# A change to a kernel

A Trainium2 kernel in raw Bass. Each change is traced through the code before it is run; then its result is given, and at the end why.

## The inputs

The reference program's inputs, by name, type and shape:

~~~text
L0_attn_x: float32 [4, 1024, 256]
L0_attn_w_attn: float32 [256, 768]
L0_attn_w_proj: float32 [256, 256]
L0_ffn_wqkv: float32 [2, 256, 1536]
L0_ffn_q_scale: float32 [2, 64]
L0_ffn_k_scale: float32 [2, 64]
L0_ffn_wo: float32 [2, 512, 256]
L0_ffn_ln_g: float32 [2, 256]
L0_ffn_ln_b: float32 [2, 256]
L0_ffn_w1: float32 [2, 256, 1364]
L0_ffn_b1: float32 [2, 1364]
L0_ffn_w2: float32 [2, 682, 256]
L0_ffn_b2: float32 [2, 256]
L1_attn_Wq: float32 [256, 256]
L1_attn_bq: float32 [256]
L1_attn_Wk: float32 [256, 256]
L1_attn_bk: float32 [256]
L1_attn_Wv: float32 [256, 256]
L1_attn_bv: float32 [256]
L1_attn_Wu: float32 [256, 256]
L1_attn_bu: float32 [256]
L1_attn_Wo: float32 [256, 256]
L1_attn_bo: float32 [256]
L1_attn_ln_w: float32 [256]
L1_attn_ln_b: float32 [256]
L1_ffn_W1: float32 [1024, 256]
L1_ffn_b1: float32 [1024]
L1_ffn_W2: float32 [256, 1024]
L1_ffn_b2: float32 [256]
~~~

## The kernel

This version passes the check below. Parts that the changes do not touch are left out, as marked.

~~~python
from contextlib import ExitStack
import numpy as np
import concourse.bass as bass
from concourse import mybir
F32 = mybir.dt.float32
F32R = mybir.dt.float32r
BF16 = mybir.dt.bfloat16
ALU = mybir.AluOpType
ACT = mybir.ActivationFunctionType
AX = mybir.AxisListType
P = 128
B, N, D = 4, 1024, 256
# ... lines 13 to 15 left out
DEPTH = 2
NRUN = 2 * DEPTH
# ... lines 18 to 24 left out
U = 4
NIT = NT // U
GRP = NIT
SCALE = 8.0
BIG = 3.0e38
# ... lines 30 to 38 left out
LAST0 = (CH - 1) * GRP * NRUN
OFF = 16
PAIRS = [(0, 4), (1, 5), (2, 6), (3, 7)]
NG = len(PAIRS)
def shape_constants():
# ... lines 44 to 64 left out
    masks = np.where(np.concatenate([window(none), window(prv)], 1), 0, BIG).astype(f)
# ... lines 66 to 73 left out
    return {"c_rot": np.ascontiguousarray(rot.reshape(P, -1)), "c_mask": masks, "c_misc": misc}
MI, MC, MB, MD, MK = 0, P, 2 * P, 2 * P + 4 * VA, 3 * P + 4 * VA
MISC = MK + NT
def build(nc, a, out):
    ctx = ExitStack()
    with ctx:
# ... lines 80 to 86 left out
        x_v = a["L0_attn_x"].rearrange("b (t p) c -> p (b t) c", p=P)
        out_v = out.rearrange("b (t p) c -> p (b t) c", p=P)
        bank = [ctx.enter_context(nc.psum_tensor(f"bank{i}", [P, 512], F32)) for i in range(8)]
        X = sb("X", [P, NT, D])
# ... lines 91 to 100 left out
        masks = sb("masks", [P, 4 * P])
        masksel = masks[:, :].rearrange("p (i k) -> p i k", i=2)
        mask1 = masks[:, 2 * P:4 * P]
# ... lines 104 to 121 left out
        s_raw, s_raw2, s_small = sem("raw"), sem("raw2"), sem("small")
# ... lines 123 to 221 left out
        s_x = [sem(f"s_x{i}") for i in range(2)]
# ... lines 223 to 229 left out
        s_dvAG, s_plRV, s_dvXN, s_peTR, s_acHI, s_dvLO = sem("s_dvAG"), sem("s_plRV"), sem("s_dvXN"), sem("s_peTR"), sem("s_acHI"), sem("s_dvLO")
# ... lines 231 to 245 left out
        everything = [s_prepV, *s_x, s_raw, s_lndvST, s_lndvAG, s_lnplRV, s_lndvXN, s_lnsST, s_prepA, s_prepB, s_small, s_raw2,
# ... lines 247 to 249 left out
                      s_acOT, s_dvOT, s_peWO, s_dvY, s_plM0, s_dvST, s_dvAG, s_plRV, s_dvXN, s_peTR, s_acHI, s_dvLO,
# ... lines 251 to 254 left out
                      z_dvYS, z_dvYA, z_plYR, z_dvYN, z_peTK, z_acTK, z_peYB, g_peKV, g_dvKV,
                      g_acK, g_peKK, g_dvC, g_peQ, g_acQ, g_peO, g_dvS2, g_dvA2, g_acO, g_plR2, g_peU, g_dvO, g_plO,
                      g_dvU, g_plBO]
        def tensor_program(e):
            prep = {'raw': 0, 'raw2': 0, 'small': 0, 'A': 0, 'B': 0, 'V': 0, 'P': 0}
            need = {}
            cnt = {}
            def inside(T):
                return not isinstance(T, int) or 0 <= T < NT
            def loop(n, body):
                with e.Fori(0, n) as i:
                    body(i)
            def three(o, lh, ll, rh, rl, start, stop):
# ... lines 268 to 274 stand in the diff
            e.wait_ge(s_prepV, prep['V'] + OFF)
            def loads_A(l):
                prep['raw'] += 16
                prep['raw2'] += 16
                prep['small'] += 16
                for i, name in enumerate(('L0_ffn_q_scale', 'L0_ffn_k_scale')):
                    prep['small'] += 16
                prep['B'] += 6
            def prep_A():
                need.update(prep)
                prep['A'] += 4
                prep['V'] += 2
                prep['B'] += 5
            def pass_A(run, ffn_first):
# ... lines 289 to 445 left out
                e.wait_ge(s_prepV, need['V'] + 1 + OFF)
                slot(-3, U - 3)
                e.wait_ge(s_prepV, need['V'] + 2 + OFF)
                e.wait_ge(s_prepB, need['B'] + (2 if run else 4) + OFF)
                slot(-2, U - 2)
                e.wait_ge(s_prepB, need['B'] + 5 + OFF)
# ... lines 452 to 485 left out
            def ffn(pas, cb, l0, final=False, next_loads=None, more=False, follow=None):
                ternary, joined = l0 and pas == NRUN - 1, pas == NRUN
                nch, LAG, TRAT = (CH, 2, 3) if l0 else (CF, 3, 5)
                G0 = GRP * pas
                def tr(n):
                    G = G0 + n
                    e.wait_ge(s_dvXN, U * G + U + OFF)
# ... lines 493 to 507 left out
                def piece(n, c, par):
                    ci = cb + nch * n + c
                    G = G0 + n
# ... lines 511 to 514 left out
                    if joined and isinstance(n, int) and n == 0:
# ... lines 516 to 528 left out
                def w2_(n, c, par):
                    G = G0 + n
                    acc = (bank[6], bank[7]) if l0 or par == 0 else (bank[3], bank[5])
                    e.wait_ge(s_dvHL, cb + nch * n + c + 1 + OFF)
                    last = c == nch - 1
                    if l0 and c == 0 and isinstance(n, int) and n == 0:
                        e.wait_ge(s_prepV, need['V'] + OFF)
                        e.wait_ge(s_prepB, need['B'] + OFF)
                        e.wait_ge(s_dvY, NT * (pas + 1) + OFF)
                    if joined and c == 0 and isinstance(n, int) and n == 0:
                        e.wait_ge(s_prepV, cnt['V'] + 5 + OFF)
                        e.wait_ge(s_prepB, cnt['B'] + 2 + OFF)
                    for u in range(U):
# ... lines 542 to 546 left out
                        if opens:
                            e.wait_ge(s_dvYB, U * (G - (1 if l0 or joined and isinstance(n, int) and n == 0 else 2)) + u + 2 + OFF)
                        if not l0:
# ... lines 550 to 552 left out
                            i = e.matmul(o, hidl[:, c % RING, lt], raw2_r[:, :, c * P:(c + 1) * P], start=False, stop=last, skip_group_check=True)
                        elif last:
# ... lines 555 to 560 left out
                        if last:
                            i.then_inc(s_peW2, 1)
                    if not last:
# ... lines 564 to 573 left out
                def group(n, par, pending=None):
                    first = isinstance(n, int) and n == 0
                    final_ = isinstance(n, int) and n == GRP - 1
# ... lines 577 to 597 left out
                def rest(pending=None):
                    if l0:
# ... lines 600 to 602 left out
                        need.update(prep)
# ... lines 604 to 611 left out
                    elif not more:
                        e.wait_ge(s_dvYB, U * (G0 + GRP) + OFF)
# ... lines 614 to 616 left out
            def linear_attention():
# ... lines 618 to 624 left out
                loads_A(0)
# ... lines 626 to 747 left out
            def gated_attention():
                e.wait_ge(s_raw, prep['raw'] + OFF)
                e.wait_ge(s_raw2, prep['raw2'] + OFF)
                e.wait_ge(s_small, prep['small'] + OFF)
# ... lines 752 to 831 left out
                def batch(b, last):
# ... lines 833 to 846 left out
                        if t < TB:
                            u_(b, t)
                        if 2 <= t < TB + 2:
                            pr(b, t - 2)
                loop(B - 1, lambda b: batch(b, False))
                batch(B - 1, True)
                e.wait_ge(z_dvX, NT + NT + OFF)
            loads_A(0)
            first_rest = ffn(NRUN, CH * GRP * NRUN, False)
            for c in range(2):
                for l in range(DEPTH):
                    run = DEPTH * c + l
                    more = l + 1 < DEPTH
# ... lines 860 to 865 stand in the diff
                    pass_A(run, first)
                    rest()
                if c == 0:
                    linear_attention()
            first_rest[1](lambda: last_w2[0]())
            loads_gate()
            gated_attention()
            first, rest = ffn(NRUN + 1, CH * GRP * NRUN + CF * GRP, False, True)
            first()
            rest()
        def scalar_program(e):
            prep = {'raw': 0, 'raw2': 0, 'small': 0, 'A': 0, 'B': 0, 'V': 0, 'P': 0}
            need = {}
            cnt = {}
            def inside(T):
                return not isinstance(T, int) or 0 <= T < NT
            def loop(n, body):
                with e.Fori(0, n) as i:
# ... lines 884 to 890 stand in the diff
            e.wait_ge(s_prepV, prep['V'] + OFF)
            def loads_A(l):
                prep['raw'] += 16
                prep['raw2'] += 16
                prep['small'] += 16
                for i, name in enumerate(('L0_ffn_q_scale', 'L0_ffn_k_scale')):
                    prep['small'] += 16
                prep['B'] += 6
            def prep_A():
                e.wait_ge(s_raw, prep['raw'] + OFF)
                raw3 = raw[:, :].rearrange('p (k n) -> p k n', k=KD)
                for i in (1, 0, 2):
                    w = slice(i * INNER, (i + 1) * INNER)
                    e.activation(wq_h[:, :, w], raw3[:, :, w], ACT.Copy).then_inc(s_prepA, 1)
                need.update(prep)
# ... lines 906 to 908 left out
            def wo_weights(run):
                e.wait_ge(s_raw2, need['raw2'] + OFF)
# ... lines 911 to 1013 left out
            def w1_begin():
                e.wait_ge(s_raw, prep['raw'] + OFF)
                prep['V'] += 2
                need.update(prep)
            def w1_piece(i):
                W1 = raw[:, 0:KD * 2 * HID].rearrange('p (k n) -> p k n', k=KD)
                d0, s0, n = W1_PIECES[i]
                if i == 2:
                    e.wait_ge(s_prepV, need['V'] + OFF)
# ... lines 1023 to 1025 left out
            def prep_w2(pas):
                W2 = raw2[:, 0:CH * D].rearrange('p (k n) -> p k n', k=CH)
                e.wait_ge(s_raw2, prep['raw2'] + OFF)
                e.wait_ge(s_small, prep['small'] + OFF)
                e.wait_ge(s_peWO, NT * (pas + 1) + OFF)
# ... lines 1031 to 1043 left out
            def ffn(pas, cb, l0, final=False, next_loads=None, more=False):
                ternary, joined = l0 and pas == NRUN - 1, pas == NRUN
                nch, TRAT = (CH, 3) if l0 else (CF, 5)
                G0 = GRP * pas
                def tr(n, par):
                    G = G0 + n
                    behind = ternary and isinstance(n, int) and n == GRP
# ... lines 1051 to 1057 left out
                def slot_free(n, c):
                    G = G0 + n
                    base = LAST0 + (CF - 1) * (G - GRP * NRUN)
# ... lines 1061 to 1066 left out
                def piece(n, c):
                    ci = cb + nch * n + c
                    G = G0 + n
# ... lines 1070 to 1091 left out
                def group(n, par):
                    first = isinstance(n, int) and n == 0
                    final_ = isinstance(n, int) and n == GRP - 1
# ... lines 1095 to 1109 left out
                if joined:
                    e.wait_ge(s_small, cnt['small'] + OFF)
                elif l0:
                    e.wait_ge(s_small, prep['small'] + OFF)
                if not joined:
                    tr(0, 0)
                if l0:
                    prep_w2(pas)
# ... lines 1118 to 1121 left out
                if not more and not ternary:
                    e.wait_ge(s_dvYB, U * (G0 + GRP) + OFF)
            def loads_lin():
                prep['raw'] += 32
            def linear_attention():
# ... lines 1127 to 1135 left out
                loads_A(0)
# ... lines 1137 to 1202 left out
            def gated_attention():
                e.wait_ge(s_raw, prep['raw'] + OFF)
                e.wait_ge(s_raw2, prep['raw2'] + OFF)
                e.wait_ge(s_small, prep['small'] + OFF)
# ... lines 1207 to 1238 left out
                def batch(b, last):
# ... lines 1240 to 1247 left out
                    for t in range(TB + 3):
                        if 1 <= t <= TB:
                            y_(b, t - 1)
                loop(B - 1, lambda b: batch(b, False))
                batch(B - 1, True)
                e.wait_ge(z_dvX, NT + NT + OFF)
            loads_A(0)
            for c in range(2):
                for l in range(DEPTH):
                    run = DEPTH * c + l
                    more = l + 1 < DEPTH
                    following = (lambda: loads_A(l + 1)) if more else loads_lin if c == 0 else loads_F
# ... lines 1260 to 1265 stand in the diff
                if c == 0:
                    linear_attention()
            loads_gate()
            ffn(NRUN, CH * GRP * NRUN, False)
            gated_attention()
            ffn(NRUN + 1, CH * GRP * NRUN + CF * GRP, False, True)
        def vector_program(e):
            prep = {'raw': 0, 'raw2': 0, 'small': 0, 'A': 0, 'B': 0, 'V': 0, 'P': 0}
            need = {}
            cnt = {}
            def inside(T):
                return not isinstance(T, int) or 0 <= T < NT
            def loop(n, body):
                with e.Fori(0, n) as i:
                    body(i)
            def flat(ap):
# ... lines 1282 to 1288 stand in the diff
            prep['V'] += 1
            for x in Vleft:
                for y in x:
                    i = e.memset(y[:, :], 0.0)
            i.then_inc(s_prepV, 1)
            prep['V'] += 1
            e.memset(zrow, 0.0).then_inc(s_prepV, 1)
            prep['V'] += 1
            e.wait_ge(s_prepV, prep['V'] + OFF)
            def ln_stats(n):
                r = n if isinstance(n, int) and n < 2 else 0
                if isinstance(n, int) and n < 3:
                    e.wait_ge(s_x[n % 2], 16 * (n // 2 + 1) + OFF)
                for u in range(U):
                    i = e.bn_stats(stats[r][:, u, :], tile(X, U * n + u))
                i.then_inc(s_lndvST, 1)
                e.wait_ge(s_lndvST, n + 1 + OFF)
                e.sem_inc(s_passed, 1)
                for u in range(U):
                    i = e.bn_aggr(meanvar[r][:, u, :], stats[r][:, u, :])
                i.then_inc(s_lndvAG, 1)
            def ln_norm(n):
                r = n if isinstance(n, int) and n < 2 else 0
                e.wait_ge(s_lnplRV, 2 * n + 2 + OFF)
                e.sem_inc(s_passed, 1)
                for u in range(U):
                    e.tensor_scalar(tile(Y, U * n + u), tile(X, U * n + u), meanvar[r][:, u, 0:1], rstd[r][:, u:u + 1], ALU.subtract, ALU.mult).then_inc(s_lndvXN, 1)
            def loads_A(l):
                prep['raw'] += 16
                prep['raw2'] += 16
                prep['small'] += 16
                for i, name in enumerate(('L0_ffn_q_scale', 'L0_ffn_k_scale')):
                    prep['small'] += 16
                prep['B'] += 6
            def qk_weights(i):
                raw3 = raw[:, :].rearrange('p (k n) -> p k n', k=KD)
                w = slice((1 - i) * INNER, (2 - i) * INNER)
                e.wait_ge(s_prepA, need['A'] + i + 1 + OFF)
                e.tensor_tensor(wq_l[:, :, w], raw3[:, :, w], wq_h[:, :, w].bitcast(F32), ALU.subtract).then_inc(s_prepV, 1)
            def prep_A():
                need.update(prep)
# ... lines 1330 to 1333 left out
            def ffn_source(l0, n, u):
                return HB[:, u, :] if l0 else tile(X, U * n + u)
            def ffn_stats(pas, l0, n, u0=0, u1=U):
                G = GRP * pas + n
                if l0:
                    e.wait_ge(s_sHB, 32 * (G + 1) + OFF)
                elif pas == NRUN and u0 == 0:
                    e.wait_ge(s_mdvY, 2 * n + 2 + OFF)
                    e.sem_inc(s_passed, 1)
                for u in range(u0, u1):
                    i = e.bn_stats(st[:, u, :], ffn_source(l0, n, u))
                if u1 < U:
                    return
                i.then_inc(s_dvST, 1)
                e.wait_ge(s_dvST, G + 1 + OFF)
                e.sem_inc(s_passed, 1)
                for u in range(U):
                    i = e.bn_aggr(mv[:, u, :], st[:, u, :])
                i.then_inc(s_dvAG, 1)
            def pass_A(run, finish, ffn_norm, ffn_first):
# ... lines 1354 to 1373 left out
                def rot_at(i, T):
                    pos = T - TB * (T // TB)
                    if isinstance(pos, int):
                        return rot[:, i, pos, :]
                    return flat(rot[:, i, bass.ds(nc.s_assert_within(pos, 0, TB - 1, skip_runtime_bounds_check_because='the remainder of a division by TB'), 1), :])
                def sum_(T, u, j):
# ... lines 1380 to 1382 left out
                    e.tensor_reduce(ss[:, j * HEADS:(j + 1) * HEADS], heads(half(u, j)), AX.X, ALU.add).then_inc(s_dvSS[j], 1)
# ... lines 1384 to 1421 left out
                def extra(it, u):
                    last = isinstance(it, int) and it == NIT - 1
                    if last and u == U - 1:
                        ffn_stats(run, True, 0)
                    if run == 0 and u == 1 and not (isinstance(it, int) and it > GRP - 3):
                        ln_norm(it + 2)
                    if run == 0 and u == U - 1 and not (isinstance(it, int) and it > GRP - 4):
                        ln_stats(it + 3)
# ... lines 1430 to 1448 left out
                    if inside(T + 2):
                        sum_(T + 2, (u + 2) % U, 0)
                    if inside(T + 2):
                        qk_(T + 2, (u + 2) % U, 0)
                    if inside(T - 2):
                        ot_(T - 2, (u - 2) % U)
                    if inside(T):
                        sc_(T, u, 3)
                    if inside(T):
                        sc_(T, u, 2)
                def iteration(it):
                    for u in range(U):
# ... lines 1461 to 1466 stand in the diff
                slot(-2, U - 2)
                if run == 0:
                    ln_norm(1)
                if finish:
                    finish()
# ... lines 1472 to 1477 stand in the diff
                with e.Fori(0, NIT - 2 if run else GRP - 4) as i:
                    iteration(i + 1)
                if run == 0:
                    iteration(GRP - 3)
                    iteration(GRP - 2)
                iteration(NIT - 1)
                w1_begin()
                w1_piece(0)
                slot(NT, 0)
                w1_piece(1)
                ffn_norm()
                w1_piece(2)
# ... lines 1490 to 1533 left out
            def ffn(pas, cb, l0, final=False, next_loads=None, more=False, follow=None):
                ternary = l0 and pas == NRUN - 1
                nch = CH if l0 else CF
                G0 = GRP * pas
                R = Y if l0 else X
                def norm_rows(n):
                    G = G0 + n
                    e.wait_ge(s_plRV, 2 * G + 2 + OFF)
                    e.wait_ge(s_peTR, 2 * G + OFF)
                    for u in range(U):
                        e.tensor_scalar(Xn[:, u, :], ffn_source(l0, n, u), mv[:, u, 0:1], rv[:, u:u + 1], ALU.subtract, ALU.mult).then_inc(s_dvXN, 1)
                def tr(n, par):
                    G = G0 + n
# ... lines 1547 to 1555 left out
                def slot_free(n, c):
                    G = G0 + n
                    base = LAST0 + (CF - 1) * (G - GRP * NRUN)
# ... lines 1559 to 1564 left out
                def gated_piece(n, c):
                    ci = cb + nch * n + c
                    G = G0 + n
# ... lines 1568 to 1585 left out
                def relu_piece(n, c):
                    ci = cb + nch * n + c
                    i2 = HALF * (G0 + n - GRP * NRUN) + c // 2 + 1
# ... lines 1589 to 1591 left out
                    if c % 2 == 0:
                        e.wait_ge(s_acU, ci + 1 + OFF)
                        e.tensor_copy(hi, hid[p2][:, :]).then_inc(s_xxHH, 1)
                        e.wait_ge(s_xxHH, CH * GRP * NRUN + i2 + OFF)
# ... lines 1596 to 1598 left out
                def w2_(n, par, u0, u1):
                    G = G0 + n
# ... lines 1601 to 1615 left out
                def bias_rows():
                    two = brow[:, :].unsqueeze(1).to_broadcast([P, 2, D])
                    pair = brows[:, :].rearrange('p (a c) -> p a c', a=2)
                    e.wait_ge(s_small, cnt['small'] + OFF)
# ... lines 1620 to 1622 left out
                def gated_group(n, par):
                    first = isinstance(n, int) and n == 0
                    more = not (isinstance(n, int) and n == GRP - 1)
                    for c in range(CH):
# ... lines 1627 to 1629 left out
                        if c == 0 and more:
                            ffn_stats(pas, l0, n + 1)
# ... lines 1632 to 1646 left out
                def relu_group(n, par, pending=None):
                    first = isinstance(n, int) and n == 0
                    more = not (isinstance(n, int) and n == GRP - 1)
                    for c in range(CF):
# ... lines 1651 to 1653 left out
                        if c == 0 and more:
                            ffn_stats(pas, l0, n + 1, 0, 2)
                        if c == 1 and more:
                            ffn_stats(pas, l0, n + 1, 2, U)
# ... lines 1658 to 1683 left out
                def finish():
                    w2_(GRP - 1, 1, 0, U)
                    e.wait_ge(s_dvYB, U * (G0 + GRP) + OFF)
                if l0:
                    return norm, first, rest, finish if more or ternary else None
                return (lambda: ffn_stats(pas, l0, 0)), norm, first, rest
            def loads_lin():
                prep['raw'] += 32
            def linear_attention():
# ... lines 1693 to 1702 left out
                loads_A(0)
                causal = misc[:, MC:MC + P]
                def st_(T, u):
# ... lines 1706 to 1708 left out
                    e.bn_stats(st0[:, r, :], tile(X, T)).then_inc(z_dvST, 1)
# ... lines 1710 to 1714 left out
                def nx_(T, u):
# ... lines 1716 to 1718 left out
                    e.tensor_scalar(Xn0[r][:, :], tile(X, T), mv0[:, r, 0:1], rv0[:, r:r + 1], ALU.subtract, ALU.mult).then_inc(z_dvXN, 1)
# ... lines 1720 to 1749 left out
                def pr(T, u):
                    e.wait_ge(z_pePR, T + 1 + OFF)
                    e.tensor_tensor(tile(X, T), bank[3][:, 0:D], tile(X, T), ALU.add).then_inc(z_dvX, 1)
                def ys_(T, u):
# ... lines 1754 to 1756 left out
                    e.bn_stats(stats[1][:, r, :], tile(X, T)).then_inc(z_dvYS, 1)
# ... lines 1758 to 1762 left out
                def yn_(T, u):
                    r = u % 2
                    e.wait_ge(z_plYR, 2 * T + 2 + OFF)
                    e.tensor_scalar(tile(Y, T), tile(X, T), meanvar[1][:, r, 0:1], rstd[1][:, r:r + 1], ALU.subtract, ALU.mult).then_inc(z_dvYN, 1)
# ... lines 1767 to 1820 left out
            def gated_attention():
                e.wait_ge(s_raw, prep['raw'] + OFF)
                e.wait_ge(s_raw2, prep['raw2'] + OFF)
                e.wait_ge(s_small, prep['small'] + OFF)
# ... lines 1825 to 1831 left out
                def ln1(b):
                    for t in range(TB):
                        i = e.bn_stats(st1[:, t, :], tile(X, TB * b + t))
# ... lines 1835 to 1840 left out
                def ln2(b, t):
# ... lines 1842 to 1844 left out
                    e.tensor_scalar(Xn1[t % 2][:, :], tile(X, T), mv1[:, t, 0:1], rv1[:, t:t + 1], ALU.subtract, ALU.mult).then_inc(z_dvXN, 1)
# ... lines 1846 to 1905 left out
                def pr(b, t):
# ... lines 1907 to 1911 left out
                    e.tensor_tensor(tile(X, T), o, tile(X, T), ALU.add).then_inc(z_dvX, 1)
                def batch(b, last):
# ... lines 1914 to 1923 left out
                    if not last:
# ... lines 1925 to 1940 left out
                e.wait_ge(z_dvX, NT + NT + OFF)
            loads_A(0)
            first_norm = ffn(NRUN, CH * GRP * NRUN, False)
            for c in range(2):
                for l in range(DEPTH):
                    run = DEPTH * c + l
                    more = l + 1 < DEPTH
                    following = (lambda: loads_A(l + 1)) if more else loads_lin if c == 0 else loads_F
                    if run == 0:
                        finish = None
                        ln_stats(0)
                        ln_norm(0)
# ... lines 1953 to 1960 stand in the diff
                    rest()
                    finish = next_finish
                if c == 0:
                    linear_attention()
            loads_gate()
            first_norm[3](finish)
            gated_attention()
            for step in ffn(NRUN + 1, CH * GRP * NRUN + CF * GRP, False, True):
                step()
        def gpsimd_program(e):
            prep = {'raw': 0, 'raw2': 0, 'small': 0, 'A': 0, 'B': 0, 'V': 0, 'P': 0}
            need = {}
            cnt = {}
            def inside(T):
                return not isinstance(T, int) or 0 <= T < NT
            def loop(n, body):
                with e.Fori(0, n) as i:
                    body(i)
            def flat(ap):
# ... lines 1980 to 1986 stand in the diff
                r = n if isinstance(n, int) and n < 2 else 0
                e.wait_ge(s_lndvAG, n + 1 + OFF)
                e.tensor_tensor(rstd[r][:, :], meanvar[r][:, :, 1], eps[:, 0:U], ALU.add).then_inc(s_lnplRV, 1)
                e.wait_ge(s_lnplRV, 2 * n + 1 + OFF)
                e.tensor_tensor(rstd[r][:, :], rstd[r][:, :], mhalf[:, 0:U], ALU.pow).then_inc(s_lnplRV, 1)
            def loads_A(l):
                prep['raw'] += 16
                prep['raw2'] += 16
                prep['small'] += 16
                for i, name in enumerate(('L0_ffn_q_scale', 'L0_ffn_k_scale')):
                    prep['small'] += 16
                prep['B'] += 6
# ... lines 1999 to 2008 left out
            def rotary_tables():
                e.wait_ge(s_small, prep['small'] + OFF)
# ... lines 2011 to 2016 left out
            def prep_A(run):
                need.update(prep)
# ... lines 2019 to 2025 left out
                e.wait_ge(s_prepA, need['A'] + 3 + OFF)
# ... lines 2027 to 2031 left out
                e.wait_ge(s_prepA, need['A'] + 4 + OFF)
                e.tensor_tensor(flat(wo_l[:, :, :]), raw2[:, 0:KI * D], flat(wo_h[:, :, :]).bitcast(F32), ALU.subtract).then_inc(s_prepB, 1)
            def ffn_stats(pas, l0, n):
                G = GRP * pas + n
                e.wait_ge(s_dvAG, G + 1 + OFF)
                e.tensor_tensor(rv[:, :], mv[:, :, 1], eps[:, 0:U], ALU.add).then_inc(s_plRV, 1)
                e.wait_ge(s_plRV, 2 * G + 1 + OFF)
                e.tensor_tensor(rv[:, :], rv[:, :], mhalf[:, 0:U], ALU.pow).then_inc(s_plRV, 1)
            def pass_A(run):
# ... lines 2041 to 2061 left out
                    e.wait_ge(s_dvRS[gi // 2], G + 1 + OFF)
                    pair = Pb[gi][:, :].rearrange('p (h k) -> p h k', h=2)
                    e.tensor_tensor(pair, pair, rs[:, 2 * gi:2 * gi + 2].unsqueeze(2).to_broadcast([P, 2, KW]), ALU.mult).then_inc(s_plPN[gi], 1)
                def mask_of(it):
                    e.wait_ge(s_dvMX[2], NT * run + U * it - U + 1 + OFF)
                    e.wait_ge(s_dvMX[3], NT * run + U * it - U + 1 + OFF)
                    odd = it - 2 * (it // 2)
                    if not isinstance(odd, int):
                        odd = nc.s_assert_within(odd, 0, 1, skip_runtime_bounds_check_because='the remainder of a division by two')
                    e.tensor_copy(mask0, masksel[:, bass.ds(odd, 1), :].rearrange('p a k -> p (a k)')).then_inc(s_plM0, 1)
                def extra(it, u):
                    last = isinstance(it, int) and it == NIT - 1
                    if u == 1 and (not last):
# ... lines 2075 to 2081 stand in the diff
                    if inside(T + 1):
                        pn_(T + 1, (u + 1) % U, 1)
                    if inside(T + 1):
                        pn_(T + 1, (u + 1) % U, 0)
                    if inside(T + 4):
                        add_(T + 4, (u + 4) % U, 1)
                    if inside(T + 1):
                        pn_(T + 1, (u + 1) % U, 3)
                    if inside(T + 1):
                        pn_(T + 1, (u + 1) % U, 2)
                    if inside(T + 4):
                        pow_(T + 4, (u + 4) % U)
                def iteration(it):
                    for u in range(U):
                        slot(U * it + u, u)
# ... lines 2097 to 2102 stand in the diff
                with e.Fori(0, NIT - 2 if run else GRP - 4) as i:
                    iteration(i + 1)
                if run == 0:
                    iteration(GRP - 3)
                    iteration(GRP - 2)
                iteration(NIT - 1)
                for T in range(NT, NT + 0):
                    slot(T, T % U)
                ffn_stats(run, True, 0)
                e.wait_ge(s_dvY, NT * (run + 1) + OFF)
            def loads_B(l):
                prep['raw'] += 16
                prep['raw2'] += 64
# ... lines 2116 to 2136 left out
            def ffn(pas, cb, l0, final=False, next_loads=None, more=False):
                ternary = l0 and pas == NRUN - 1
                G0 = GRP * pas
                def cut(j):
                    e.wait_ge(s_prepV, cnt['V'] + 3 + OFF)
                    e.wait_ge(s_prepP, cnt['P'] + 1 + j + OFF)
                    a_, b_ = (raw[:, bass.ds(D * j, D)], W2raw[:, :, bass.ds(P * j, P)])
                    e.tensor_scalar(tern[:, 0:D], a_, thr[:, 6:7], None, ALU.is_lt)
                    e.tensor_scalar(tern2, b_, thr[:, 7:8], None, ALU.is_lt)
                    e.tensor_scalar(a_, a_, thr[:, 4:5], None, ALU.is_gt)
                    e.tensor_scalar(b_, b_, thr[:, 5:6], None, ALU.is_gt).then_inc(s_prepB, 1)
                    e.wait_ge(s_prepB, cnt['B'] + 2 * j + 3 + OFF)
                    e.tensor_tensor(tern[:, 0:D], a_, tern[:, 0:D], ALU.subtract)
                    e.tensor_tensor(tern2, b_, tern2, ALU.subtract).then_inc(s_prepB, 1)
                def merge(n):
                    e.wait_ge(s_dvYB, U * (G0 + n + 1) + OFF)
                    v, w = (X[:, bass.ds(U * n, U), :], Y[:, bass.ds(U * n, U), :])
                    e.tensor_scalar(flat(w), flat(w), 0.5, None, ALU.mult).then_inc(s_mdvY, 1)
# ... lines 2155 to 2166 stand in the diff
                if l0:
                    prep_w1()
                    prep_w2()
                    next_loads()
                if ternary:
                    e.memset(ones[:, :], 1.0).then_inc(s_prepB, 1)
                    e.memset(bone[:, :].bitcast(F32), 1.0 / TAILG).then_inc(s_prepB, 1)
                group(0, False)
                if more:
                    rotary_tables()
                if ternary:
                    for n in range(1, GRP - 1):
                        group(n, False)
                else:
                    loop(GRP - 2, lambda i: group(i + 1, False))
# ... lines 2182 to 2187 stand in the diff
            def loads_lin():
                prep['raw'] += 32
            def linear_attention():
                e.wait_ge(s_raw, prep['raw'] + OFF)
                for i in range(2):
                    e.memset(qkp[i][:, :, :, :], 0.0).then_inc(s_prepB, 1)
                    e.memset(va[i][:, :, D0:VA], 1.0).then_inc(s_prepB, 1)
                    e.memset(va[i][:, :, VA:32], 0.0).then_inc(s_prepB, 1)
                e.memset(halves[:, :], 0.5).then_inc(s_prepB, 1)
                e.memset(ysb[:, :], 0.0).then_inc(s_prepB, 1)
                prep['A'] += 2
                prep['B'] += 8
                prep['V'] += 2
                e.wait_ge(s_prepB, prep['B'] + OFF)
                loads_A(0)
                def mg(T, u):
# ... lines 2204 to 2206 left out
                    e.tensor_tensor(tile(X, T), tile(X, T), yhalf[:, :], ALU.add).then_inc(z_plMG, 1)
# ... lines 2208 to 2219 left out
                def slot(T, u):
# ... lines 2221 to 2226 left out
                    if isinstance(T, int) and 2 <= T < 8:
                        if T == 2:
                            e.wait_ge(s_small, prep['small'] + OFF)
# ... lines 2230 to 2249 left out
            def gated_attention():
                e.wait_ge(s_raw, prep['raw'] + OFF)
                e.wait_ge(s_raw2, prep['raw2'] + OFF)
                e.wait_ge(s_small, prep['small'] + OFF)
# ... lines 2254 to 2260 left out
                def bo(b):
                    e.wait_ge(z_dvXN, NT + TB * b + TB + OFF)
                    v = X[:, bass.ds(TB * b, TB), :]
# ... lines 2264 to 2276 left out
                def batch(b, last):
                    bo(b)
                    if not last:
# ... lines 2280 to 2283 left out
                            u_(b, t)
                ln1(0)
                loop(B - 1, lambda b: batch(b, False))
                batch(B - 1, True)
                e.wait_ge(z_dvX, NT + NT + OFF)
            loads_A(0)
            for c in range(2):
                for l in range(DEPTH):
                    run = DEPTH * c + l
                    more = l + 1 < DEPTH
                    following = (lambda: loads_A(l + 1)) if more else loads_lin if c == 0 else loads_F
                    if run == 0:
# ... lines 2296 to 2305 stand in the diff
                if c == 0:
                    linear_attention()
            loads_gate()
            ffn(NRUN, CH * GRP * NRUN, False)
            gated_attention()
            ffn(NRUN + 1, CH * GRP * NRUN + CF * GRP, False, True)
        def sync_program(e):
            prep = {'raw': 0, 'raw2': 0, 'small': 0, 'A': 0, 'B': 0, 'V': 0, 'P': 0}
            need = {}
            def inside(T):
                return not isinstance(T, int) or 0 <= T < NT
            def loop(n, body):
                with e.Fori(0, n) as i:
                    body(i)
            def flat(ap):
                return ap.rearrange('p a c -> p (a c)')
# ... lines 2322 to 2328 stand in the diff
                dst = ya[bass.ds(P * T + n // 2 + 1, U * P), :].rearrange('(u p) c -> p u c', p=P)
                e.dma_start(dst, Y[:, bass.ds(T, U), P:D]).then_inc(s_lnsST, 16)
            def ln_stored(n):
                e.wait_ge(s_lnsST, 16 * (n + 1) + OFF)
            def loads_A(l):
                one = bass.ds(l, 1)
                e.dma_start(raw[:, :].rearrange('p (k n) -> p k n', k=KD), a['L0_ffn_wqkv'][one, :, :].rearrange('a (k p) n -> p (a k) n', p=P)).then_inc(s_raw, 16)
                prep['raw'] += 16
                e.dma_start(raw2[:, 0:KI * D].rearrange('p (k n) -> p k n', k=KI), a['L0_ffn_wo'][one, :, :].rearrange('a (k p) n -> p (a k) n', p=P)).then_inc(s_raw2, 16)
                prep['raw2'] += 16
                e.dma_start(rot[:, :, :, :].rearrange('p a t d -> p (a t d)'), a['c_rot']).then_inc(s_small, 16)
                prep['small'] += 16
                for i, name in enumerate(('L0_ffn_q_scale', 'L0_ffn_k_scale')):
                    e.dma_start(scales[:, i * DH:(i + 1) * DH], a[name][one, :].to_broadcast([P, DH])).then_inc(s_small, 16)
                    prep['small'] += 16
                prep['B'] += 6
            def prep_A():
                need.update(prep)
# ... lines 2347 to 2364 left out
            def ffn_load(pas, n):
                e.wait_ge(s_dvXN, U * (GRP * pas + n) + OFF)
# ... lines 2367 to 2370 left out
            def pass_A(run):
                def extra(it, u):
                    last = isinstance(it, int) and it == NIT - 1
                    if last and u == 1:
# ... lines 2375 to 2377 left out
                def vs_(T, u):
                    G = NT * run + T
                    e.wait_ge(s_pePV[1], G + OFF)
                    e.wait_ge(s_acV, NT * run + (min(T + 2, NT) if isinstance(T, int) else T + 2) + OFF)
# ... lines 2382 to 2392 left out
                def iteration(it):
                    if run == 0 and not (isinstance(it, int) and it > GRP - 2):
                        ln_stored(it + 1)
                    for u in range(U):
                        slot(U * it + u, u)
                        extra(it, u)
                        if run == 0 and u == 2 and not (isinstance(it, int) and it > GRP - 3):
# ... lines 2400 to 2413 left out
            def loads_B(l):
# ... lines 2415 to 2426 left out
                e.dma_start(vec[:, 0:KD], a['L0_ffn_ln_g'][one, :].rearrange('a (k p) -> p (a k)', p=P), allow_slow_non_contiguous=True).then_inc(s_small, 16)
                prep['small'] += 16
                e.dma_start(vec[:, 4:4 + KD], a['L0_ffn_ln_b'][one, :].rearrange('a (k p) -> p (a k)', p=P), allow_slow_non_contiguous=True).then_inc(s_small, 16)
                prep['small'] += 16
                b1 = a['L0_ffn_b1']
                for j in range(2):
                    e.dma_start(bias1[:, j * CH:j * CH + CH - 1], b1[one, j * HID:j * HID + (CH - 1) * P].rearrange('a (k p) -> p (a k)', p=P), allow_slow_non_contiguous=True).then_inc(s_small, 16)
                    prep['small'] += 16
                    r0 = TAILG * j
                    e.dma_start(bias1[r0:r0 + HTAIL, j * CH + CH - 1:j * CH + CH], b1[one, j * HID + (CH - 1) * P:(j + 1) * HID].rearrange('a p -> p a'), allow_slow_non_contiguous=True).then_inc(s_small, 16)
# ... lines 2437 to 2444 left out
            def loads_F():
# ... lines 2446 to 2449 left out
                e.dma_start(bias2[:, :], a['L1_ffn_b1'].rearrange('(c p) -> p c', p=P), allow_slow_non_contiguous=True).then_inc(s_small, 16)
                prep['small'] += 16
                e.dma_start(brow[:, :], a['L1_ffn_b2'].rearrange('(a n) -> a n', a=1).to_broadcast([P, D])).then_inc(s_small, 16)
# ... lines 2453 to 2457 left out
            def ffn(pas, cb, l0, final=False, next_loads=None, more=False):
                G0 = GRP * pas
                def w2_(n):
                    G = G0 + n
                    if l0 and pas < NRUN - 1 or final:
# ... lines 2463 to 2467 left out
                        else:
                            e.dma_start(out_v[:, bass.ds(T, U), :], X[:, bass.ds(T, U), :]).then_inc(s_stb, 16)
                def group(n):
                    if l0:
                        ffn_load(pas, n + 2)
                    w2_(n)
                if l0:
                    ffn_load(pas, 1)
# ... lines 2476 to 2484 left out
                if more:
                    e.wait_ge(s_peTR, 2 * (G0 + GRP) + OFF)
                    e.wait_ge(s_stb, 16 * (G0 + 1) + OFF)
                    first_tiles(pas + 1)
                w2_(GRP - 1)
                e.wait_ge(s_dvYB, U * (G0 + GRP) + OFF)
                if l0 and pas < NRUN - 1:
                    e.wait_ge(s_stb, 16 * (G0 + GRP) + OFF)
                if final:
                    e.wait_ge(s_stb, 16 * GRP * NRUN + OFF)
# ... lines 2495 to 2499 left out
            def linear_attention():
# ... lines 2501 to 2506 left out
                loads_A(0)
# ... lines 2508 to 2525 left out
            def loads_gate():
# ... lines 2527 to 2532 left out
                e.dma_start(wkv[:, :, D:2 * D], w('L1_attn_Wv')).then_inc(s_raw, 16)
                prep['raw'] += 16
                for dst, name in ((wqg, 'L1_attn_Wq'), (wug, 'L1_attn_Wu'), (wog, 'L1_attn_Wo')):
                    e.dma_start(dst, w(name)).then_inc(s_raw, 16)
                    prep['raw'] += 16
                for dst, name in ((bkv[:, 0:D], 'bk'), (bkv[:, D:2 * D], 'bv'), (burow, 'bu'), (lnw, 'ln_w'), (lnb, 'ln_b'), (borow, 'bo')):
                    e.dma_start(dst, row('L1_attn_' + name)).then_inc(s_raw2, 16)
                    prep['raw2'] += 16
                e.dma_start(vec[:, 0:KD], a['L1_attn_bq'].rearrange('(k p) -> p k', p=P), allow_slow_non_contiguous=True).then_inc(s_small, 16)
                prep['small'] += 16
            def gated_attention():
                prep['A'] += 1
# ... lines 2545 to 2557 stand in the diff
                    more = l + 1 < DEPTH
# ... lines 2559 to 2570 stand in the diff
                        prep_A()
                    loads_B(l)
                    pass_A(run)
                    ffn(run, CH * GRP * run, True, next_loads=following, more=more)
                if c == 0:
                    linear_attention()
            e.wait_ge(s_peW2, U * GRP * NRUN + OFF)
            loads_gate()
            ffn(NRUN, CH * GRP * NRUN, False)
            gated_attention()
            ffn(NRUN + 1, CH * GRP * NRUN + CF * GRP, False, True)
        block = ctx.enter_context(nc.Block())
# ... lines 2583 to 2612 left out
~~~

## The check

Each version is built for the chip and then run in the instruction-level simulator with its race detector on. The run must end, and the outputs must be finite and agree with the reference within bounds. A version can fail by a data race, a semaphore race, a deadlock, NaN or inf, wrong values, a read of memory that it has not written, or a refusal by the build. The simulator fills memory that was never written with NaN and refuses most reads of bytes that still belong to an earlier tile.

## Change 1, to the kernel above

~~~diff
--- before.py
+++ after.py
@@ -268,7 +268,7 @@
                 e.matmul(o, lh, rh, start=start, stop=False)
                 e.matmul(o, lh, rl, start=False, stop=False)
                 return e.matmul(o, ll, rh, start=False, stop=stop)
-            prep['small'] += 64
+            prep['small'] += 48
             for x in everything[0::2]:
                 e.sem_inc(x, OFF)
             prep['V'] += 4
@@ -860,6 +860,7 @@
                     following = (lambda: loads_A(l + 1)) if more else loads_lin if c == 0 else loads_F
                     if run == 0:
                         e.wait_ge(s_small, prep['small'] + OFF)
+                        prep['small'] += 16
                     prep_A()
                     loads_B(l)
                     first, rest = ffn(run, CH * GRP * run, True, next_loads=following, more=more, follow=first_rest[0] if run == NRUN - 1 else None)
@@ -884,7 +885,7 @@
                     body(i)
             def flat(ap):
                 return ap.rearrange('p a c -> p (a c)')
-            prep['small'] += 64
+            prep['small'] += 48
             for x in everything[1::2]:
                 e.sem_inc(x, OFF)
             prep['V'] += 4
@@ -1260,6 +1261,7 @@
                     prep_A()
                     if run == 0:
                         wo_weights(run)
+                        prep['small'] += 16
                     loads_B(l)
                     pass_A(run)
                     ffn(run, CH * GRP * run, True, next_loads=following, more=more)
@@ -1282,7 +1284,7 @@
                 return ap.rearrange('p a c -> p (a c)')
             def tile(buf, T):
                 return flat(buf[:, bass.ds(T, 1), :])
-            prep['small'] += 64
+            prep['small'] += 48
             e.memset(mhalf[:, :], -0.5).then_inc(s_prepV, 1)
             prep['V'] += 1
             e.memset(eps[:, :], 1e-05).then_inc(s_prepV, 1)
@@ -1461,6 +1463,8 @@
                         slot(U * it + u, u)
                         extra(it, u)
                 slot(-3, U - 3)
+                if run == 0:
+                    ln_stats(1)
                 if run:
                     qk_weights(1)
                 e.wait_ge(s_prepB, need['B'] + (0 if run else 3) + OFF)
@@ -1472,6 +1476,7 @@
                 slot(-1, U - 1)
                 if run == 0:
                     ln_stats(2)
+                    e.wait_ge(s_small, need['small'] + 16 + OFF)
                 if run:
                     e.wait_ge(s_stb, 16 * GRP * run + OFF)
                 iteration(0)
@@ -1953,8 +1958,7 @@
                     prep_A()
                     if run == 0:
                         qk_weights(1)
-                        ln_stats(1)
-                        e.wait_ge(s_small, prep['small'] + OFF)
+                        prep['small'] += 16
                     loads_B(l)
                     norm, first, rest, next_finish = ffn(run, CH * GRP * run, True, next_loads=following, more=more, follow=first_norm if run == NRUN - 1 else None)
                     pass_A(run, finish, norm, first)
@@ -1980,7 +1984,7 @@
                 return ap.rearrange('p a c -> p (a c)')
             def tile(buf, T):
                 return flat(buf[:, bass.ds(T, 1), :])
-            prep['small'] += 64
+            prep['small'] += 48
             prep['V'] += 4
             e.wait_ge(s_prepV, prep['V'] + OFF)
             def ln_rstd(n):
@@ -2075,7 +2079,8 @@
                         mask_of(it + 1)
                     if run == 0 and u == 2 and not (isinstance(it, int) and it > GRP - 4):
                         ln_rstd(it + 3)
-                mask_of(0)
+                if run:
+                    mask_of(0)
                 def slot(T, u):
                     if inside(T + 3):
                         add_(T + 3, (u + 3) % U, 0)
@@ -2097,6 +2102,11 @@
                         extra(it, u)
                 for T in range(-4, 0):
                     slot(T, T % U)
+                    if run == 0 and T == -4:
+                        ln_rstd(1)
+                    if run == 0 and T == -3:
+                        e.wait_ge(s_small, need['small'] + 16 + OFF)
+                        mask_of(0)
                     if run == 0 and T == -2:
                         ln_rstd(2)
                 iteration(0)
@@ -2155,12 +2165,13 @@
                     e.wait_ge(s_mdvY, 2 * n + 1 + OFF)
                     e.tensor_tensor(flat(v), flat(v), flat(w), ALU.add).then_inc(s_mdvY, 1)
                 def group(n, last):
-                    if not last:
+                    if not last and not (pas == NRUN and isinstance(n, int) and n == 0):
                         ffn_stats(pas, l0, n + 1)
                     elif ternary:
                         ffn_stats(NRUN, False, 0)
                     if ternary and not (isinstance(n, int) and n == 0):
                         cut(n - 1)
+                        e.wait_ge(s_dvXN, U * (G0 + n + 2) + OFF)
                         merge(n - 1)
                 if not l0 and pas != NRUN:
                     ffn_stats(pas, l0, 0)
@@ -2182,6 +2193,7 @@
                 group(GRP - 1, True)
                 if ternary:
                     cut(CF - 1)
+                    ffn_stats(NRUN, False, 1)
                     merge(GRP - 1)
                 elif not more:
                     e.wait_ge(s_dvYB, U * (G0 + GRP) + OFF)
@@ -2296,10 +2308,9 @@
                         first_zeros()
                         ln_rstd(0)
                         rotary_tables()
-                        ln_rstd(1)
                     prep_A(run)
                     if run == 0:
-                        e.wait_ge(s_small, prep['small'] + OFF)
+                        prep['small'] += 16
                     loads_B(l)
                     pass_A(run)
                     ffn(run, CH * GRP * run, True, next_loads=following, more=more)
@@ -2322,7 +2333,7 @@
             def tile(buf, T):
                 return flat(buf[:, bass.ds(T, 1), :])
             prep['V'] += 4
-            prep['small'] += 64
+            prep['small'] += 48
             def ln_store(n):
                 T = U * n
                 e.wait_ge(s_lndvXN, U * (n + 1) + OFF)
@@ -2545,13 +2556,11 @@
                 prep['V'] += 1
                 e.wait_ge(z_dvX, NT + NT + OFF)
             e.dma_start(X[:, 0:U, :], x_v[:, 0:U, :]).then_inc(s_x[0], 16)
-            loads_A(0)
             e.dma_start(misc[:, :], a['c_misc']).then_inc(s_small, 16)
-            e.dma_start(X[:, U:2 * U, :], x_v[:, U:2 * U, :]).then_inc(s_x[1], 16)
-            e.dma_start(masks[:, :], a['c_mask']).then_inc(s_small, 16)
             e.wait_ge(s_prepV, prep['V'] + OFF)
             for y in (ya, yb):
                 e.dma_start(y.rearrange('(b n) c -> b n c', b=B)[:, 0, :], zrow).then_inc(s_small, 16)
+            loads_A(0)
             for c in range(2):
                 for l in range(DEPTH):
                     run = DEPTH * c + l
@@ -2559,12 +2568,16 @@
                     following = (lambda: loads_A(l + 1)) if more else loads_lin if c == 0 else loads_F
                     if run == 0:
                         ln_store(0)
+                        e.dma_start(X[:, U:2 * U, :], x_v[:, U:2 * U, :]).then_inc(s_x[1], 16)
                         e.wait_ge(s_small, prep['small'] + OFF)
                         ln_stored(0)
                         first_tiles(run)
+                        e.dma_start(masks[:, :], a['c_mask']).then_inc(s_small, 16)
+                        prep['small'] += 16
                         e.dma_start(X[:, 2 * U:NT, :], x_v[:, 2 * U:NT, :]).then_inc(s_x[0], 16)
                         ln_store(1)
                         prep_A()
+                        e.wait_ge(s_small, prep['small'] + OFF)
                     else:
                         if l == 0:
                             first_tiles(run)
~~~

### Trace

1. Hunks, in order.
- Tensor: base `prep['small']` 64→48; `+= 16` after its run-0 wait.
- Scalar: base 48; `+= 16` after `wo_weights`.
- Vector: base 48. `ln_stats(1)` moves from before `pass_A` to after `slot(-3)`. The `s_small` wait moves to before `iteration(0)`, as `need['small'] + 16`.
- GpSimd: base 48. `ln_rstd(1)` moves after slot -4. `mask_of(0)` for run 0 moves after slot -3, behind an `s_small` wait.
- GpSimd ffn: `ffn_stats(NRUN, False, 1)` leaves group 0 of pass NRUN for the end of the ternary pass, before `merge(GRP-1)`. A `s_dvXN` wait precedes each looped merge.
- Sync: `loads_A(0)` goes after the zero rows, X[U:2U] after `ln_store(0)`, masks after `first_tiles`, then a wait before `loads_B`.

2. Count of `s_small`. Sync issues misc (16) and two zero rows (32), which gives 48. `loads_A` adds rot (16) and two scales (32), which gives 96. Masks give 112. Every program starts 48+48=96 and later adds 16, so each enters `loads_B` at 112. All waits also carry OFF=16, added once to each semaphore. The ledgers agree.

3. Can a wait for 96 be met by the wrong increments? The masks DMA is issued only after sync's `e.wait_ge(s_small, prep['small'] + OFF)` at 96, so 96 means exactly the first six DMAs in full. The loads of `loads_B` come only after sync's new wait at 112, so 112 means those plus masks. This respects the Trainium skill's DMA page, by which only the full count shows that data landed. No mixing.

4. Value of `need['small']`. Vector: `prep_A` runs `need.update(prep)` at 96, then `prep['small'] += 16`; `pass_A` waits 96+16=112. GpSimd has the same order: `prep_A(run)`, `+= 16`, `loads_B`, `pass_A`. `ffn(...)` is called on vector before `pass_A`, but the retained `need['B']` wait in `pass_A` relies on the same dictionary. Its hidden interior cannot be checked further.

5. Who reads small data on vector before the later wait? Slots -3, -2 and -1 now run without a direct `s_small` wait. `qk_(T + 2, ..., 0)` first works on tile 0 in slot -2 and may use rot. GpSimd's `rotary_tables` waits at 96, which includes rot and both scales, and vector waits `need['B'] + 3` before slot -2, with `need['B']` holding the 6 of `loads_A`. Rot is reached through that wait. The full body of `qk_` is left out.

6. Mask reads. The printed `sc_(T,u,3)` and `sc_(T,u,2)` first touch tile 0 in `iteration(0)`, after the wait at 112. The calls for pairs 0 and 1 are left out. Even at a skew of one tile, slot -1 would handle tile 0, whose mask is the one copied by `mask_of(0)`. That copy follows GpSimd's own wait at 112 and increments `s_plM0`. Tile 1 would then fall in slot 0, after vector's wait. `mask_of(0)` itself waits for -3+OFF on both `s_dvMX`, as there is no earlier reader of mask0. For runs 1 to 3 it stays in front. One `s_plM0` increment for `it=0` remains in every run.

7. Does the start-up chain close on itself? Sync: `ln_store(0)` waits `s_lndvXN` ≥ 4 from vector's `ln_norm(0)`, which precedes `prep_A`. X[4:8] is issued next. Vector after slot -3 waits `s_x[1]` ≥ 16 and bumps `s_lndvAG` to 2. GpSimd after slot -4 waits for that 2 and raises `s_lnplRV` to 4. Vector's `ln_norm(1)` after slot -2 waits 4.
The question is whether vector's slot -3 or -2 needs anything GpSimd does in or after slot -4.
GpSimd slot -4 holds only `add_(0,...,1)` and `pow_(0)`. The half-0 sum is vector's slot -2, matched by GpSimd's slot -3 `add_(T + 3,...,0)`. The half-1 sum is in the left-out lines; with the same skew as half 0, it falls in vector's slot -2. The order is then: vector -3, `ln_stats(1)`, vector -2, GpSimd -4, GpSimd `ln_rstd(1)`, vector's `ln_norm(1)`. No cycle on the printed lines.

8. Masks and that chain. GpSimd waits at 112 after slot -3. Sync issues masks after 96, `ln_stored(0)` and `first_tiles(0)`, before `ln_store(1)`, whose wait on `s_lndvXN` ≥ 8 needs vector's `ln_norm(1)`. So masks do not depend on vector's slot -2.

9. X and statistics. `ln_stats(2)` waits `s_x[0]` ≥ 32, met by X[0:4] and X[8:32]. The second is issued after sync, by way of `ln_store(0)`, has seen vector past the first wait, so 16 was unambiguous. `stats[1]` and `meanvar[1]` are separate from slot 0, and `ln_norm(1)` reads index 1 before `ln_stats(2)` writes index 0. `ln_norm(0)`, the reader of index 0, is awaited by `ln_store(0)`. `zrow` is read only after sync's `s_prepV` wait, which still precedes the zero-row DMAs.

10. Ternary merges. NT=32, U=4, NIT=GRP=8, G0=24. Norm of group G brings `s_dvXN` to 4(G+1).
- n=1: wait 4·27=108, norm of G=26; its rv comes from `ffn_stats(...,2)` at the head of this same group.
- n=4: wait 120, norm of G=29; rv issued at the head of group 4.
- n=7: wait 132, norm of G=32, the first of pass NRUN. Its rv is `ffn_stats(NRUN, False, 0)` at the head of group 7, and its vector statistics wait `s_mdvY` ≥ 2, given by `merge(0)` in group 1.
Does that norm need `merge(6)` or `cut(7)`? `norm_rows` waits `s_plRV` 66 and `s_peTR` 64, the transposes of G=31. `cut(6)` precedes the new wait. Vector's left-out code around `follow` is unseen, though scalar's `behind = ternary ... n == GRP` agrees that the transpose for G=32 lies inside the ternary pass. No printed wait turns back to `merge(6)`.

11. Moved `ffn_stats(NRUN, False, 1)`. It waits `s_dvAG` ≥ 34, from `relu_group(0)` at c=1 on vector, whose c=0 half waits `s_mdvY` ≥ 4. `merge(1)` ran in group 2. The pieces c=0,1 need ternary weights; all eight cuts, with `cut(CF - 1)` last, come before it. `merge(7)` now follows. Its 16 on `s_mdvY` is needed by vector's statistics for n=7, far later. The pending `finish` waits only `s_dvYB`, made by vector from tensor's output, so its place before or after the statistics makes no cycle. Other waits in the left-out c=0,1 lines are not visible.

12. Is that call counted once? In pass NRUN group 0 the first branch is false and `ternary` is false, so it is skipped. Groups 1 to 6 call n=2..7. `s_plRV` runs 65, 66 for n=0, then 67, 68, then 69 on: no gap. rv is single, but GpSimd overwrites it only after `s_dvAG` 34, which vector raises behind `norm_rows(0)`. A completed increment of a later vector instruction stands behind the earlier read, since the Trainium skill's TensorE page calls the VectorE queue strict FIFO. Pass NRUN+1 has `pas != NRUN` and is unchanged.

13. Weighing. The counts balance, every moved read has an ordered producer, and the new waits point backward along the printed chains. The riskiest new access is vector's and GpSimd's read of `masks`, now loaded late; `e.wait_ge(s_small, need['small'] + 16 + OFF)` on each engine closes it. The remaining risk is a cycle in left-out parts, around `relu_group(0)` or the prologue slots. The forecast is a pass.

Verdict before the run: it passes the check (chance of passing: 82 in 100).

### Result

The version passed the check. It also gave the right result on a Trainium2 chip.

## Why change 1 passed

A near version failed with a semaphore race:

~~~text
SemaphoreRace: Pool (I-30085) waits for semaphore $102 small >= 128, which can be met by SP (I-32665) (incremented it to 128) and also by SP (I-32682) (incremented it to 224): on hardware the wait may pass after either.
~~~

From that version to this one:

~~~diff
--- before.py
+++ after.py
@@ -2578,4 +2578,5 @@
                         ln_store(1)
                         prep_A()
+                        e.wait_ge(s_small, prep['small'] + OFF)
                     else:
                         if l == 0:
~~~

The weak place is the wait that vector and GpSimd now make for the late masks: `e.wait_ge(s_small, need['small'] + 16 + OFF)`. Six DMAs (misc, two zero rows, rot, two scales) bring the ledger to 96, masks to 112, and OFF makes the waited value 128. `loads_B` adds more DMAs to the same `s_small`. Sync's `e.wait_ge(s_small, prep['small'] + OFF)` after `prep_A()` holds them back until the masks' full count has arrived, so 128 can only mean masks.

The near version lacks exactly that line. Its message has Pool waiting for `small >= 128`, met by I-32665 (to 128) or by I-32682 (to 224). The first is by count the masks DMA, and the second is likely a `loads_B` load, six increments of 16 later. The rule comes from the message: a wait is a race when it can also be met by an increment that it did not count and that is ordered neither after the wait nor after the increments it counted. The Trainium skill's DMA page gives the chip's reason: in-flight DMAs sharing a semaphore can fill the count before the earlier one has landed. Then `mask_of(0)` could copy masks not yet loaded.

The split at 96 is safe likewise, because masks are issued behind sync's own wait at 96. The changed version passed in the simulator and gave the right result on a chip; the near version's behaviour on a chip is not run.

The trace in hindsight. The forecast was right. Step 3 decided it: it held that `loads_B` "come only after sync's new wait at 112", the very line whose absence fails the near version. Recounted: 48+48=96, 112 with masks, 128 with OFF; the merge waits 108, 120 and 132; `s_dvAG` 34; `s_plRV` 65 to 68. Step 11's claim that `finish` waits only `s_dvYB` goes beyond the print: `finish` first calls `w2_(GRP - 1, 1, 0, U)`, whose lines are left out. Step 13 credits the reader's wait alone, which suffices only with step 3's sync wait. Steps 5, 6, 7, 10 and 11 rested partly on left-out lines (`rotary_tables`, the first mask reader, the half-1 sum, `follow`, the relu pieces). The pass settles their doubts about a deadlock or a race in the simulated run.

To carry over. When a DMA load moves late and its readers wait for a middle count on a shared semaphore, check that the next DMA on that semaphore is ordered after that full count, as by a wait on the issuing queue, or after the readers' waits.
